# A change to a kernel

A Trainium2 kernel in raw Bass for eight cores. Each change is traced through the code before it is run; then its result is given, and at the end why.

## The inputs

From the reference program:

~~~python
kernel_name = 'mk_seq_preln_d1_jaxref_1024_ed2715'
def setup_inputs(seed: int = 0):
    np.random.seed(seed)
    _w = jnp.asarray
    def _L0_attn_setup():
        import jax, jax.numpy as jnp
        import numpy as np
        B, S, E, H = (2, 2048, 1024, 16)
        D = E // H
        key = jax.random.key(seed)
        ks = jax.random.split(key, 8)
        hidden_states = jax.random.normal(ks[0], (B, S, E), dtype=jnp.float32)
        Wq = jax.random.normal(ks[1], (E, E), dtype=jnp.float32) * 0.02
        Wk = jax.random.normal(ks[2], (E, E), dtype=jnp.float32) * 0.02
        Wv = jax.random.normal(ks[3], (E, E), dtype=jnp.float32) * 0.02
        bq = jnp.zeros((E,), jnp.float32)
        bk = jnp.zeros((E,), jnp.float32)
        bv = jnp.zeros((E,), jnp.float32)
        eye = jnp.eye(E, dtype=jnp.float32)
        Wfq = eye + jax.random.normal(ks[4], (E, E), dtype=jnp.float32) * 0.02
        Wfk = eye + jax.random.normal(ks[5], (E, E), dtype=jnp.float32) * 0.02
        bfq = jnp.zeros((E,), jnp.float32)
        bfk = jnp.zeros((E,), jnp.float32)
        return dict(hidden_states=hidden_states, Wq=Wq, bq=bq, Wk=Wk, bk=bk, Wv=Wv, bv=bv, Wfq=Wfq, bfq=bfq, Wfk=Wfk, bfk=bfk)
    _L0_attn_in = _L0_attn_setup()
    def _L0_ffn_setup():
        import jax, jax.numpy as jnp
        import numpy as np
        HIDDEN = 1024
        INNER = 4096
        def _weight_quant(w):
            scale = 1.0 / jnp.clip(jnp.mean(jnp.abs(w)), 1e-05)
            wq = jnp.clip(jnp.round(w * scale), -1.0, 1.0) / scale
            return w + jax.lax.stop_gradient(wq - w)
        def _act_quant(x):
            scale = 127.0 / jnp.clip(jnp.max(jnp.abs(x), axis=-1, keepdims=True), 1e-05)
            xq = jnp.clip(jnp.round(x * scale), -128.0, 127.0) / scale
            return x + jax.lax.stop_gradient(xq - x)
        def _bitlinear(x, w):
            return jnp.einsum('bsi,oi->bso', _act_quant(x), _weight_quant(w))
        key = jax.random.key(seed)
        k0, k1, k2, k3 = jax.random.split(key, 4)
        x = jax.random.normal(k0, (4, 2048, HIDDEN), dtype=jnp.float32)
        w_gate = jax.random.normal(k1, (INNER, HIDDEN), dtype=jnp.float32) / np.sqrt(HIDDEN)
        w_up = jax.random.normal(k2, (INNER, HIDDEN), dtype=jnp.float32) / np.sqrt(HIDDEN)
        w_down = jax.random.normal(k3, (HIDDEN, INNER), dtype=jnp.float32) / np.sqrt(INNER)
        return {'x': x, 'w_gate': w_gate, 'w_up': w_up, 'w_down': w_down}
    _L0_ffn_in = _L0_ffn_setup()
    _d = {
        "L0_attn_hidden_states": _L0_attn_in["hidden_states"],
        "L0_attn_Wq": _L0_attn_in["Wq"],
        "L0_attn_bq": _L0_attn_in["bq"],
        "L0_attn_Wk": _L0_attn_in["Wk"],
        "L0_attn_bk": _L0_attn_in["bk"],
        "L0_attn_Wv": _L0_attn_in["Wv"],
        "L0_attn_bv": _L0_attn_in["bv"],
        "L0_attn_Wfq": _L0_attn_in["Wfq"],
        "L0_attn_bfq": _L0_attn_in["bfq"],
        "L0_attn_Wfk": _L0_attn_in["Wfk"],
        "L0_attn_bfk": _L0_attn_in["bfk"],
        "L0_ffn_w_gate": _L0_ffn_in["w_gate"],
        "L0_ffn_w_up": _L0_ffn_in["w_up"],
        "L0_ffn_w_down": _L0_ffn_in["w_down"],
    }
    _x0 = _d["L0_attn_hidden_states"]
    _d["L0_attn_hidden_states"] = jax.random.normal(jax.random.fold_in(jax.random.key(seed), 1), (4, 4096, 1024), dtype=_x0.dtype)
    del _x0
    return _d
~~~

## The kernel

This version passes the check below. Parts that the changes do not touch are left out, as marked.

~~~python
import numpy as np
import ml_dtypes
import concourse.bass as bass
import concourse.mybir as mybir
from concourse.bass_utils import run_bass_kernel_spmd
from contextlib import ExitStack
F32 = mybir.dt.float32
F16 = mybir.dt.float16
BF16 = mybir.dt.bfloat16
I32 = mybir.dt.int32
F8 = mybir.dt.float8e4
AX = mybir.AxisListType.X
# ... lines 13 to 16 left out
CH = D // 128
# ... lines 18 to 21 left out
TQ = 16
# ... lines 23 to 27 left out
NE = 8
# ... lines 29 to 33 left out
NPRE = 3
LAG = 3
AD = 5
FD = 4
# ... lines 38 to 41 left out
    def wait_ge(self, name, value):
        if value <= self.met.get(name, 0):
            return
        self.met[name] = value
        if self.held:
            self.e.wait_ge(*self.held)
        self.held = (self.sems[name], value)
    def put(self, inst, done=None, by=1):
        if self.held:
            inst.wait_op(self.held[0], self.held[1], "sem-ge")
            self.held = None
        if done:
            inst.then_inc(self.sems[done], by)
        return inst
    def tick(self, inst, own):
        self.put(inst, own)
        self.n += 1
        return self.n
    def after(self, own, n):
        self.wait_ge(own, n)
SEMS = """
ids idh b8 bfk bfq bv dX0 dX1 dX2 dX3 dF4 dF5
dS0 dS1 dS2 dS3 dS4 dS5 dS6 dS7 dW0 dW1 dW2 dW3
dR013 dR014 dR015 dR113 dR114 dR115 dE0 dE1 dE2 dE3 dE4 dL0 dL1 dA dB0 dB1
dH0 dH1 dG00 dG01 dG02 dG10 dG11 dG12 dY0 dY1 dY2 dY3 dY4 dY5 dXone dYone
XT V CK BK K KV Q CQ MN ctx AT G U down
# ... lines 68 to 74 stand in the diff
                   dynamic_dma_scratch_size=1024)
    def ext(name, shape, dt=F32):
        return nc.dram_tensor(name, shape, dt, kind="ExternalInput")
    x_own, x_oth = ext("x_own", [NQ, D]), ext("x_oth", [NQ, D])
    w_in = {n: ext(n, [D, D]) for n in ("wk", "wfkT", "wvT", "wq", "wfqT")}
    bk8, bq8 = ext("bk8", [128, CH]), ext("bq8", [128, CH])
    b_in = {n: ext(n, [D]) for n in ("bfk", "bfq", "bv")}
    wg_in, wu_in = ext("wgT", [D, DI]), ext("wuT", [D, DI])
    wd_in = ext("wdT", [DI, D])
    id_b, id_h = ext("id_b", [128, 128], BF16), ext("id_h", [128, 128], F16)
    y_out = nc.dram_tensor("y", [NQ, D], F32, kind="ExternalOutput")
    s_eq = nc.dram_tensor("s_eq", [TQ * D, 128], BF16, kind="Internal")
    s_aq = nc.dram_tensor("s_aq", [TQ * D, 128], BF16, kind="Internal")
    s_hq = nc.dram_tensor("s_hq", [TQ * DI, 128], BF16, kind="Internal")
    top = [1152]
    def region(size):
# ... lines 91 to 135 left out
    vrb = [sb(f"vrb{k}", D, F32, o) for k, o in enumerate(
# ... lines 137 to 141 left out
    xTs = [sb(f"xT{k}", D, BF16, o) for k, o in enumerate(
        [rXT, rXT + 2048, rXT + 4096, rXT + 6144, rXT + 8192, rXT + 10240,
         rHQ, rHQ + 2048])]
    eqs = [sb(f"eq{k}", D, BF16, o) for k, o in enumerate(
# ... lines 146 to 186 left out
    def xh_of(i):
        return xhs[i % 2 if i < NE else 0]
    def xT_of(i):
        return xTs[i if i < NE else (i - NE) % 5]
# ... lines 191 to 194 left out
    S = {n: st.enter_context(nc.semaphore(n)) for n in SEMS}
# ... lines 196 to 209 left out
                w_in["wk"].ap()[h * 512:(h + 1) * 512,
                                b * 256:(b + 1) * 256]
                .rearrange("(j p) c -> p j c", p=128),
                lambda s: s.rearrange("p (j c) -> p j c", c=256),
                wnat3[:, 4 * h:4 * h + 4, b * 256:(b + 1) * 256])
    pieces = [rows("wvT", j, wv) for j in range(CH)]
    pieces += [rows("wfkT", j, wfT) for j in range(CH)]
    pieces += [block(b, h) for b in range(4) for h in range(2)]
    for j in range(CH):
        pieces += [rows("wq", j, wnat), rows("wfqT", j, wfT)]
    NC = len(pieces)
    NV = 24
    piece_no = {(c[0], c[1]): n for n, c in enumerate(pieces)}
    EARLY = (NV, NV + 1, NV + 2, NV + 4)
    def slot_of(n):
# ... lines 225 to 234 stand in the diff
    def unit_src(w, u):
        if w < 2:
            c, h = u // 2, u % 2
            return WI[w].ap()[c * 128:(c + 1) * 128, h * 2048:(h + 1) * 2048]
        return wd_in.ap()[u * 256:(u + 1) * 256, :].rearrange(
            "(c p) i -> p c i", p=128)
    def unit_dst(w, u):
        return (wg8, wu8, wd8)[w][:, u * 2048:(u + 1) * 2048]
    kept = list(range(16 - NRET, 16))
    rest = list(range(16 - NRET))
    units = [(1, 1, u) for u in rest + kept] + [(1, 0, u) for u in rest]
    units += [(2, 1, u) for u in kept] + [(1, 0, u) for u in kept]
    own = [(2, 1, u) for u in rest] + [(2, 0, u) for u in kept + rest]
    for u in range(NP1):
        own[4 * u + 3:4 * u + 3] = [(1, 2, u)]
    units += own
    NA = len(units)
    units += [(1, 2, u) for u in range(NP1, 16)] + [(2, 2, u) for u in range(16)]
    unit_no = {k: n for n, k in enumerate(units)}
    NU = len(units)
    cq_slot = {5 + m: m for m in range(9)}
    slot_q = {i: i - TQ for i in range(TQ, TKV - DEFER)}
    late_q = list(range(TQ - DEFER, TQ))
# ... lines 258 to 276 stand in the diff
    wslot_of, k = [], 0
    for n, (p_, w, u) in enumerate(units):
        if w < 2 and u in kept:
            wslot_of.append(None)
        else:
            if n == NA:
                k = 0
            wslot_of.append(k % (NWST if n < NA else NWF))
            k += 1
    prev_in_slot, loaded = {}, {}
    for n, s in enumerate(wslot_of):
        if s is None:
            loaded[n] = (f"dR{units[n][1]}{units[n][2]}", 16)
        else:
            same = [m for m in range(n) if wslot_of[m] == s]
# ... lines 292 to 295 left out
    scaled = {n: sum(1 for m in range(n + 1) if units[m][0] == 2)
              for n in range(NU)}
    order_of_scale = {1: 1, 0: 2, 2: 3}
    def wslot(n):
        s = wslot_of[n]
        if s is None:
            k = units[n][2] - 16 + NRET
            return keep[units[n][1]][:, k * 2048:(k + 1) * 2048]
        return wst[:, s * 2048:(s + 1) * 2048]
    def start_unit(q, n):
        p_, w, u = units[n]
        dst = wslot(n)
        if w == 2:
            dst = dst.rearrange("p (c i) -> p c i", i=D)
        if wslot_of[n] is None:
            if w == 0:
                q.wait_ge("BK", 2)
# ... lines 313 to 318 stand in the diff
    seq = [("V", i) for i in range(4, NE)] + [("CK", m) for m in range(CH)]
    seq += ["BK", ("K", 0), ("K", 1)]
    for i in range(TKV):
        if i >= NE:
            seq.append(("V", i))
        if i in slot_q:
            seq.append(("Q", slot_q[i]))
        if i in cq_slot:
            seq.append(("CQ", cq_slot[i]))
        if i == TKV - 1:
            seq.append(("Q", late_q[0]))
        elif i:
            seq.append(("K", i + 1))
    seq.append(("Q", late_q[1]))
    seq.append(("Q", late_q[2]))
    bank_of = {k: n % 2 for n, k in enumerate(seq)}
    bank_of["Q", late_q[3]], bank_of["Q", late_q[4]] = 0, 2
    def raw_done(i):
        return ("VRv", 1) if i == 2 else ("VRa", i + 1 if i < 2 else i)
# ... lines 338 to 358 left out
    def aq_done(t):
        return f"dB{t % 2}", 16 * ((t - AD) // 2 + 1)
    def eld_done(t):
        return f"dL{t % 2}", 16 * (t // 2 + 1)
    def ctx_bank(t, part):
        return KB[part] if t <= FD + 1 else (KB[0], T, KB[0])[part]
    def downs(t):
        return () if t < FD else range(FD - LAG + 1) if t == FD else (t - LAG,)
    lg1 = lg[:, D:2 * D]
    lq_at = {t: lg1 for t in range(TQ - DEFER + 1)}
    lq_at[late_q[1]] = lg[:, 0:D]
    lq_at[late_q[2]] = hmid[:, 2 * D:3 * D]
    lq_at[late_q[3]] = lg1
    lq_at[late_q[4]] = hmid[:, 3 * D:4 * D]
    def xsrc(i):
        t, src = (i, x_oth) if i < TQ else (i - TQ, x_own)
        return src.ap()[t * 128:(t + 1) * 128, :]
    def tensor(e):
# ... lines 377 to 387 stand in the diff
                                    start=(c == 0), stop=(c == CH - 1)),
                           key[0] if h == 1 and c == CH - 1 else None)
        def x_lhs(i):
            x = xT_of(i)
            return lambda c: x[:, c * 128:c * 128 + 128]
        def col_lhs(m):
            return lambda c: wnat[:, c * D + m * 128:c * D + m * 128 + 128]
        def bias_sum(k, b):
            pe.wait_ge("bsum", CH * (k + 1))
            pe.wait_ge(*free[b])
            for h in range(2):
                pe.put(e.matmul(AB[b][:, 512 * h:512 * h + 512], ones[...],
                                bacc[:, 512 * h:512 * h + 512], start=True,
                                stop=True), "BK" if h else None)
        def transposes(i, out):
# ... lines 403 to 408 left out
        def v4(i, j):
            pe.wait_ge("XTe", i + 1)
            pe.wait_ge(*cast_of("wvT", j))
            for h in range(2):
                pe.put(e.matmul(
                    ps[:, 1024 * i + 512 * h:1024 * i + 512 * h + 512],
                    xT_of(i)[:, j * 128:j * 128 + 128],
                    wv[:, j * D + 512 * h:j * D + 512 * h + 512],
                    start=(j == 0), stop=(j == CH - 1)),
                    "V" if h == 1 and j == CH - 1 else None)
        def xt(i):
            pe.wait_ge(*t_free[0])
            transposes(i, Tb)
            t_free[0] = ("XTe", i + 1)
        def kv(i):
            s = i % 2
            pe.wait_ge("VRv", 1)
            pe.wait_ge(*raw_done(3))
            pe.wait_ge("VC", i + 1)
            for pr in range(NPAIR):
                pe.put(e.matmul(
                    KB[pr // 3][:, PSTR * (pr % 3):PSTR * (pr % 3) + 129],
                    ek[:, s * D + pr * 128:s * D + pr * 128 + 128],
                    vst[:, s * 1040 + pr * PSTR:s * 1040 + pr * PSTR + 129],
                    start=(i == 0 and pr % 3 == 0),
                    stop=(i == TKV - 1 and pr in (2, 5, 7))),
                    "KV" if pr == NPAIR - 1 else None)
        def k_(i):
            pe.wait_ge("XTe", i + 1)
# ... lines 438 to 447 stand in the diff
        def mean(w):
            pe.wait_ge("msum", order_of_scale[w])
            pe.wait_ge(*t_free[0])
            pe.put(e.matmul(T[:, 0:1], ones[...], msum[:, w:w + 1], start=True,
                            stop=True), "MN")
            t_free[0] = ("mean", order_of_scale[w])
        x_in = [9.9, 12.9, 16.3, 21.1]
        w_in_at = [9.8, 11.4, 14.6, 16.2, 19.4, 21.0, 22.6, 24.2]
        order4 = [(x_in[i] - 1.4, i, -1) for i in range(4)]
        order4 += [(max(x_in[i], w_in_at[j]), i, j) for i in range(4)
                   for j in range(CH)]
# ... lines 459 to 471 stand in the diff
            for j in (2 * (m // 2), 2 * (m // 2) + 1):
                pe.wait_ge(*cast_of("wk", j))
            product(("CK", m), col_lhs(m), wfT, cke_done(m))
        bias_sum(0, bank_of["BK"])
        free[bank_of["BK"]] = ("BKe", 1)
        k_(0)
        k_(1)
        for i in range(TKV):
            if i == NE:
                kv(i - 1)
            if i >= NE:
                v_(i)
            if i in slot_q:
                q_(slot_q[i])
            if i in cq_slot:
                m = cq_slot[i]
                if m < 8:
                    pe.wait_ge(*cast_of("wq", 7))
                    pe.wait_ge(*cast_of("wfqT", 7))
                    product(("CQ", m), col_lhs(m), wfT, ("CQe", m + 1))
                else:
                    bias_sum(1, bank_of["CQ", m])
                    free[bank_of["CQ", m]] = ("CQe", m + 1)
            if i in mean_at:
                mean(mean_at[i])
            if i == TKV - 1:
                q_(late_q[0])
            elif i:
                k_(i + 1)
            if i >= NE:
                kv(i)
            elif i:
                kv(i - 1)
            if NE <= i + 2 < TKV:
                xt(i + 2)
        q_(late_q[1])
        def ctx(t, part, bank):
# ... lines 509 to 512 left out
            for k, pr in enumerate(prs):
# ... lines 514 to 519 left out
        def aq_transposes(t):
            pe.wait_ge(*t_free[0])
            pe.wait_ge("idh", 16)
            pe.wait_ge("aq16", t + 1)
            for c in range(CH):
                pe.put(e.transpose(Th[:, c * 128:(c + 1) * 128],
                                   aq16[:, c * 128:(c + 1) * 128], identh[...]),
                       "AT" if c == CH - 1 else None)
            t_free[0] = ("aqT", t + 1)
        def down(t, h):
            if t:
                pe.wait_ge("y", 2 * (t - 1) + h + 1)
            else:
                pe.wait_ge("cm", 3 * (FD + 1) + 2 + h)
# ... lines 534 to 555 left out
        aq_transposes(0)
        ctx(1, 0, KB[0])
        for t in range(TQ):
            if 0 < t <= FD:
                pe.wait_ge("cm", 3 * t + 3)
                for k in range(3):
                    ctx(t + 1, k, KB[k])
            for oc in range(8):
                b = oc % 2
                k = 8 * t + oc
                if k < 2:
                    pe.wait_ge("TQ", late_q[3] + 1)
                else:
                    pe.wait_ge("silu", k - 1)
                if t < AD:
                    pe.wait_ge("aqT", t + 1)
                else:
# ... lines 573 to 584 stand in the diff
                        pe.wait_ge("TQ", late_q[4] + 1)
                        ctx(t + 1, 1, KB[1])
                        ctx(t + 1, 2, KB[2])
                    else:
                        pe.wait_ge("cm", 3 * t + 3)
                        ctx(t + 1, 0, KB[0])
                        pe.wait_ge(*t_free[0])
                        ctx(t + 1, 1, T)
                        t_free[0] = ("cm", 3 * (t + 1) + 2)
# ... lines 594 to 601 stand in the diff
        for t in range(TQ - LAG, TQ):
            down(t, 0)
            down(t, 1)
    def sync(e):
        sp = Queue(e, S)
        def load(sem, out, in_):
            sp.put(e.dma_start(out, in_), sem, 16)
        def load_x(i):
            if i >= 4:
                sp.wait_ge("XH", i - 3)
            load(x_done(i)[0], xr[:, (i % 4) * D:(i % 4 + 1) * D], xsrc(i))
        def load_bias(n, dst):
            load(n, dst[...], b_in[n].ap().rearrange("(a d) -> a d", a=1)
                 .broadcast_to([128, D]))
        def load_piece(n):
            if n >= 8:
                sp.wait_ge(*cast_at[n - 8])
            load(f"dS{n % 8}", pieces[n][3](slot_of(n)), pieces[n][2])
# ... lines 620 to 630 left out
        for i in range(4, NE):
# ... lines 632 to 635 left out
        for n in range(8, NV):
# ... lines 637 to 640 left out
        for n in range(NV, NV + 8):
            load_piece(n)
        def load_xf(t):
# ... lines 644 to 647 left out
            elif k < 4:
                sp.wait_ge("XH", TKV - 3 + k)
            elif k < NXF:
# ... lines 651 to 654 left out
        for i in range(TKV):
            if i < 2:
                for n in range(NV + 8 + 4 * i, NV + 12 + 4 * i):
# ... lines 658 to 660 left out
            if i == NE:
# ... lines 662 to 666 left out
            elif i >= TKV - 4:
# ... lines 668 to 671 left out
        def load_eld(t):
            if t >= 2:
                sp.wait_ge("ctx", 3 * (t - 2) + 3)
            elif t == 1:
# ... lines 676 to 684 left out
        def aq_move(t):
            sp.wait_ge("aqb", t - AD + 1)
# ... lines 687 to 692 left out
            sp.wait_ge("dA", 16 * (t - AD + 1))
# ... lines 694 to 707 left out
        def hq_back(t):
            for h in range(2):
                if t >= 3:
                    sp.wait_ge("down", 2 * (t - 3) + 2)
                if t == 2 and h == 0:
                    sp.wait_ge(*y_done(1))
                sp.wait_ge("Q", TQ)
                sp.wait_ge("EQ", TQ - 1)
                for k in range(NEQ):
                    sp.wait_ge(*eqs_done(TQ - 1 - k))
                sp.wait_ge(f"dH{h}", 16 * (t + 1))
                b, o = hqT_at(t, 16 * h)
                sp.put(e.dma_start(b[:, o:o + 2048], hq_rows(t, h),
                                   transpose=True), f"dG{h}{t % 3}", 16)
        load_eld(0)
        for n in range(NA, NA + NWF):
            start_unit(sp, n)
        load_eld(1)
        load_xf(4)
        load_xf(5)
        for t in range(TQ):
            if t + 2 < TQ:
                load_eld(t + 2)
            if t == 0:
# ... lines 732 to 742 stand in the diff
                load_xf(NXF)
            if NXF < t + 2 < TQ:
                load_xf(t + 2)
            if t == FD + 1:
                hq_back(2)
            if t > FD:
                hq_back(t - 2)
            if AD <= t + 1 < TQ:
                aq_move(t + 1)
        hq_back(TQ - 2)
        hq_out(TQ - 1)
        hq_back(TQ - 1)
        for t in range(TQ - 1 - LAG, TQ):
            store_y(t)
        for t in range(TQ - NXF, TQ):
            sp.wait_ge(*y_done(t))
        sp.put(e.nop())
    def vector(e):
        v = Queue(e, S)
        def cast(n):
            name, j, _, view, out = pieces[n]
            v.wait_ge(f"dS{n % 8}", 16 * (n // 8 + 1))
            if n >= NV:
                v.wait_ge("BK", 1)
            v.put(e.tensor_copy(out, view(slot_of(n))), "castv")
        def stats(i):
            s = i % 4
            v.wait_ge(*x_done(i))
            for h in range(2):
                k = v.tick(e.bn_stats(
                    bnst[:, s * 12 + 6 * h:s * 12 + 6 * h + 6],
                    xr[:, s * D + 512 * h:s * D + 512 * h + 512]), "dve")
            v.after("dve", k)
            v.put(e.bn_aggr(mv[:, 2 * s:2 * s + 2],
                            bnst[:, s * 12:s * 12 + 12]), "mv")
        def x_hat(i):
            s = i % 4
            v.wait_ge("r", i + 1)
            if i >= NE:
                v.wait_ge("XT", i)
            elif i >= 2:
                v.wait_ge("XT", i - 1)
            v.put(e.tensor_scalar(
                xh_of(i)[...], xr[:, s * D:(s + 1) * D], mv[:, 2 * s:2 * s + 1],
                rr[:, s:s + 1], op0=ALU.subtract, op1=ALU.mult), "XH")
        def xt_out(i):
            v.wait_ge("XT", i + 1)
            v.put(e.tensor_copy(xT_of(i)[...], bank4(i) if i < 4 else Tb), "XTe")
# ... lines 791 to 800 left out
        def tq(t):
# ... lines 802 to 805 left out
            elif t == late_q[1]:
                v.wait_ge("EK", TKV)
            elif t == late_q[3]:
# ... lines 809 to 821 left out
        def cqe(m):
# ... lines 823 to 827 left out
            else:
                v.wait_ge("BK", 2)
                v.wait_ge("bfq", 16)
                v.put(e.tensor_tensor(bqc[...], bqc[...], b, op=ALU.add), "CQe")
        def mean1(w):
            v.wait_ge("unit", unit_no[1, w, 15] + 1)
            v.put(e.reduce_sum(msum[:, w:w + 1], absc[:, 16 * w:16 * w + 16],
                               axis=AX), "msum")
# ... lines 836 to 846 left out
        def bias_row(k, j):
            v.wait_ge("b8", 32)
            v.wait_ge(*cast_of(("wfkT", "wfqT")[k], j))
# ... lines 850 to 852 left out
                inst = e.scalar_tensor_tensor(bacc[...], w, b, bacc[...],
                                              op0=ALU.mult, op1=ALU.add)
            else:
                if k:
                    v.wait_ge("BK", 1)
                inst = e.tensor_scalar(bacc[...], w, b, None, op0=ALU.mult)
            v.put(inst, "bsum")
        def rz_(i):
            v.wait_ge("EK", i + 1)
            v.put(e.reciprocal(rz[:, i % 2:i % 2 + 1], zk[:, i % 2:i % 2 + 1]),
                  "rz")
        v.put(e.memset(ones[...], 1.0), "memset")
        v.put(e.memset(cst[:, 0:1], EPS), "memset")
        v.put(e.memset(cst[:, 1:2], -ROUND32), "memset")
        v.put(e.memset(kvs[...], 0.0), "memset")
# ... lines 868 to 893 stand in the diff
            cast(n)
        cke(0)
        bias_row(0, 0)
        bias_row(0, 1)
        cast(20)
        cke(2)
        bias_row(0, 2)
        bias_row(0, 3)
        cast(22)
        cke(4)
        bias_row(0, 4)
        bias_row(0, 5)
        cke(6)
        bias_row(0, 6)
        bias_row(0, 7)
        v.wait_ge("bfk", 16)
        v.wait_ge("BK", 1)
# ... lines 911 to 917 stand in the diff
        tk(1)
        cast(NV + 4)
        for i in range(TKV):
            if i:
                rz_(i)
            if NE <= i + 2 < TKV:
# ... lines 924 to 930 stand in the diff
            if i in mean_at:
                mean1(mean_at[i])
                mean2(mean_at[i])
            if i in slot_q:
                tq(slot_q[i])
                mq(slot_q[i])
            if i in cq_slot:
                cqe(cq_slot[i])
            if 0 < i < TKV - 1:
                tk(i + 1)
            if NE <= i + 2 < TKV:
                xt_out(i + 2)
            if i - 5 in range(CH):
                bias_row(1, i - 5)
        tq(late_q[0])
# ... lines 946 to 957 left out
        def ctx(t, part, bank):
# ... lines 959 to 974 left out
            v.wait_ge("xb", t + 1)
# ... lines 976 to 1014 left out
        def ln2c(t):
            s = 8 * (t % 2)
            v.wait_ge("xc", t + 1)
            k = v.tick(e.tensor_reduce(l2[:, s + 1:s + 2], tmp[...], axis=AX,
                                       op=ALU.max, apply_absolute_value=True),
                       "dve")
            v.after("dve", k)
            if t:
                v.wait_ge("r2", t)
            else:
                v.wait_ge("r2a", 1)
            v.put(e.tensor_scalar(
                l2[:, s + 2:s + 3], l2[:, s + 1:s + 2], l2[:, s:s + 1], EPS,
                op0=ALU.mult, op1=ALU.max), "mxr")
            v.wait_ge("mxr", t + 1)
            k = v.tick(e.reciprocal(l2[:, s + 3:s + 4], l2[:, s + 2:s + 3]),
                       "dve")
            v.after("dve", k)
            v.put(e.tensor_scalar(
                l2[:, s + 4:s + 5], l2[:, s + 3:s + 4], l2[:, s:s + 1], 127.0,
                op0=ALU.mult, op1=ALU.mult), "f2")
            v.wait_ge("deq", 2)
            for k in range(2):
                v.put(e.tensor_scalar(
                    l2[:, s + 5 + k:s + 6 + k], l2[:, s + 2:s + 3],
                    msum[:, 8 + k:9 + k], None, op0=ALU.mult), "sgu")
        def aqt(t):
            s = t % 2
            v.wait_ge("AT", t + 1)
            v.put(e.tensor_scalar(aqT[:, s * D:(s + 1) * D], Th, -ROUND16, None,
                                  op0=ALU.add), "aqT")
        def aq_row(t):
            v.wait_ge("aq16", t + 1)
            v.put(e.tensor_scalar(aq16[...].bitcast(BF16), aq16[...], -ROUND16,
                                  None, op0=ALU.add), "aqb")
# ... lines 1050 to 1057 stand in the diff
        mq(late_q[2])
        tq(late_q[4])
        mq(late_q[3])
        mq(late_q[4])
        def y_(t, h):
            x2 = xf(t, 512 * h, 512 * h + 512)
            d = 8 * (t % 8)
            if h == 0:
                v.wait_ge("hc", t + 1)
                v.wait_ge("deq", 3)
                k = v.tick(e.tensor_scalar(
                    hsc[:, d + 3:d + 4], hsc[:, d + 1:d + 2], msum[:, 10:11],
                    None, op0=ALU.mult), "dve")
                v.after("dve", k)
            v.wait_ge("down", 2 * t + h + 1)
            v.put(e.scalar_tensor_tensor(
                x2, KB[1 + h], hsc[:, d + 3:d + 4], x2, op0=ALU.mult,
                op1=ALU.add), "y")
        def h_(t, oc):
# ... lines 1077 to 1083 left out
            elif k > 1:
# ... lines 1085 to 1091 left out
                v.put(e.tensor_reduce(
                    hmx[:, s2 + k:s2 + k + 1], hmid[:, D * k:D * k + D],
                    axis=AX, op=ALU.max, apply_absolute_value=True), "hmx")
        def h_scale(t):
            s, s2 = 8 * (t % 8), 4 * (t % 2)
            v.wait_ge("hmx", 4 * t + 4)
            k = v.tick(e.tensor_reduce(hsc[:, s:s + 1], hmx[:, s2:s2 + 4],
                                       axis=AX, op=ALU.max), "dve")
            v.after("dve", k)
            v.put(e.tensor_scalar(hsc[:, s + 1:s + 2], hsc[:, s:s + 1], EPS,
                                  1.0 / 127.0, op0=ALU.max, op1=ALU.mult), "hc")
            v.wait_ge("hc", t + 1)
            v.put(e.reciprocal(hsc[:, s + 2:s + 3], hsc[:, s + 1:s + 2]), "hs")
        for t in range(TQ):
            if 0 < t <= FD:
                for k in range(3):
# ... lines 1108 to 1116 stand in the diff
                        ctx(t + 1, 0, ctx_bank(t + 1, 0))
# ... lines 1118 to 1135 stand in the diff
        for t in range(TQ - LAG, TQ):
            y_(t, 0)
            y_(t, 1)
    def scalar(e):
        a = Queue(e, S)
        last_junk = [0]
        def rstd(i):
            s = i % 4
            a.wait_ge("memset", 4)
            a.wait_ge("mv", i + 1)
            k = a.tick(e.activation(lnv[:, s:s + 1], mv[:, 2 * s + 1:2 * s + 2],
                                    ACTF.Ln, bias=cst[:, 0:1], scale=1.0), "act")
            a.after("act", k)
            a.put(e.activation(rr[:, s:s + 1], lnv[:, s:s + 1], ACTF.Exp,
                               bias=0.0, scale=-0.5), "r")
        def cast(n):
            name, j, _, view, out = pieces[n]
            a.wait_ge(f"dS{n % 8}", 16 * (n // 8 + 1))
            if n >= NV:
                a.wait_ge("BK", 1)
            a.put(e.activation(out, view(slot_of(n)), ACTF.Copy, bias=0.0,
                               scale=1.0), "casta")
# ... lines 1158 to 1164 stand in the diff
            a.wait_ge("CK", m + 1)
            a.put(e.activation(wck[:, m * D:(m + 1) * D], AB[bank_of["CK", m]],
                               ACTF.Copy, bias=0.0, scale=1.0), "CKa")
        def unit(n):
            p_, w, u = units[n]
            b = wslot(n)
            if p_ == 1:
                k = 16 * w + u
                a.wait_ge(*loaded[n])
                if wslot_of[n] is None and last_junk[0]:
                    a.wait_ge("unit", last_junk[0])
                a.put(e.activation(
                    junk[...] if wslot_of[n] is None else b, b, ACTF.Abs,
                    bias=0.0, scale=1.0, accum_out=absc[:, k:k + 1],
                    saturate=False), "unit")
                if wslot_of[n] is None:
                    last_junk[0] = n + 1
                return
            a.wait_ge("usc", scaled[n])
            if w == 0 and u == 16 - NRET:
                a.wait_ge("BK", 2)
# ... lines 1186 to 1198 stand in the diff
        cast(3)
        rstd(3)
# ... lines 1201 to 1215 stand in the diff
        cast(19)
        cke(1)
        cast(21)
        cke(3)
        cast(23)
        unit(0)
        cke(5)
        unit(1)
        cke(7)
        unit(2)
        def ek_(i):
            a.wait_ge("MK", i + 1)
            if i >= 2:
                a.wait_ge("KV", i - 1)
            a.put(e.activation(
# ... lines 1231 to 1233 left out
        def ve(i):
            s = i % 2
            b = vraw(i) if i < NE else AB[bank_of["V", i]]
            o = vst[:, s * 1040:(s + 1) * 1040].rearrange(
                "p (c k) -> p c k", k=PSTR)
            if i < NE:
                a.wait_ge(*raw_done(i))
            else:
                a.wait_ge("V", i + 1)
# ... lines 1243 to 1248 left out
            a.put(e.activation(
# ... lines 1250 to 1252 left out
                scale=1.0), "VC")
        def eq_(t):
# ... lines 1255 to 1257 left out
            else:
                a.wait_ge("BK", 2)
            a.wait_ge("MQ", t + 1)
            a.put(e.activation(
                eq_buf(t)[...], lq_at[t], ACTF.Exp,
                bias=nm[:, 2 + t % 6:3 + t % 6], scale=1.0), "EQ")
            if t <= TQ - DEFER:
                a.wait_ge("EQ", t + 1)
                store_eq(a, t)
        def tail_unit(k):
            unit(NA + k)
            start_unit(a, NA + k + NWF)
        ek_(0)
        ve(0)
        ek_(1)
        for i in range(TKV):
            us = slot_units[i]
# ... lines 1275 to 1286 stand in the diff
            if NE <= i + 3 < TKV:
                rstd(i + 3)
            if i in slot_q:
                eq_(slot_q[i])
            for n in us[1:2]:
                unit(n)
            if 0 < i < TKV - 1:
                ek_(i + 1)
            for n in us[2:]:
                unit(n)
        tail_unit(0)
        a.wait_ge("KV", TKV)
        a.wait_ge("memset", 4)
        for b in (1, 2):
            npr = 3 if b < 2 else 2
# ... lines 1302 to 1322 left out
        def aq(t):
            s = 8 * (t % 2)
            a.wait_ge("f2", t + 1)
            if t > AD:
                a.wait_ge("dA", 16 * (t - AD))
            elif t:
# ... lines 1329 to 1335 left out
        def silu_(t, oc):
# ... lines 1337 to 1340 left out
            elif n == 2:
# ... lines 1342 to 1348 left out
        def hq_(t, g):
            if t:
                a.wait_ge(f"dH{g // 2}", 16 * t)
            else:
                a.wait_ge("EQ", TQ - 1)
            a.wait_ge("hr", 4 * t + g + 1)
            a.put(e.activation(
                hqs[:, g * D:(g + 1) * D], hmid[:, g * D:(g + 1) * D],
                ACTF.Copy, bias=-ROUND32, scale=1.0), "hq")
        for t in range(TQ):
            us = ffn_units.get(t, {})
            for oc in range(8):
                if 0 < t <= FD and oc < 2:
                    hq_(t - 1, 2 * oc)
                    silu_(t, oc)
# ... lines 1364 to 1370 stand in the diff
                    if us[oc] + NWF < NU:
                        start_unit(a, us[oc] + NWF)
            if t >= FD:
                for g in range(4):
                    hq_(t, g)
    def gpsimd(e):
        g = Queue(e, S)
        def unit(n):
            p_, w, u = units[n]
            if p_ == 1:
                return
            b = wslot(n)
            if wslot_of[n] is None:
                g.wait_ge("unit", unit_no[1, w, u] + 1)
            else:
                g.wait_ge(*loaded[n])
            g.wait_ge("scale", order_of_scale[w])
            g.put(e.tensor_scalar(b, b, msum[:, 4 + w:5 + w], ROUND32,
                                  op0=ALU.mult, op1=ALU.add), "usc")
        def x_bias(t):
            g.wait_ge("bv", 16)
            g.wait_ge(*x2in_done(t))
            g.put(e.tensor_tensor(xf(t), xf(t), bvb[...], op=ALU.add), "xb")
        def h_round(t, k):
            o = hmid[:, k * D:(k + 1) * D]
            s = 8 * (t % 8) + 2
# ... lines 1397 to 1402 stand in the diff
        x_bias(0)
        x_bias(1)
        for t in range(TQ):
            if t:
                for k in range(4):
                    h_round(t - 1, k)
            if t + 2 < TQ:
                x_bias(t + 2)
            for n in ffn_units.get(t, {}).values():
                unit(n)
        for k in range(4):
            h_round(TQ - 1, k)
    with nc.Block() as blk:
        blk.tensor(tensor)
        blk.vector(vector)
# ... lines 1418 to 1422 left out
def _layouts(inputs):
# ... lines 1424 to 1426 left out
    B, S, _ = hs.shape
    half = S // 2
    base = {
# ... lines 1430 to 1433 left out
        "wfqT": np.ascontiguousarray(f32("L0_attn_Wfq").T),
# ... lines 1435 to 1446 left out
    for c in range(2 * B):
# ... lines 1448 to 1451 left out
        maps.append(m)
    return maps
def kernel(**inputs):
    nc = build_nc()
    res = run_bass_kernel_spmd(nc, _layouts(inputs), core_ids=list(range(8)))
    B, S, E = inputs["L0_attn_hidden_states"].shape
# ... lines 1458 to 1463 left out
~~~

## The check

Each version is built for the chip and then run in the instruction-level simulator with its race detector on. The run must end, and the outputs must be finite and agree with the reference within bounds. A version can fail by a data race, a semaphore race, a deadlock, NaN or inf, wrong values, a read of memory that it has not written, or a refusal by the build. The simulator fills memory that was never written with NaN and refuses most reads of bytes that still belong to an earlier tile. The race detector takes semaphore waits and drains, with what follows from them, as order. Queue order serves between TensorE's matmuls and transposes, except in the row-tile case below; on another engine it does not order a compute instruction's write after an earlier compute instruction's read, whatever the distance. It also counts as data races, when nothing orders them, two engines on one PSUM bank and 32-partition quadrant, reads included; two matmuls from different row tiles of one tiling mode into one bank and quadrant; and two Pool instructions in which different Q7 cores both read or both write the same 16 partitions, the cores being counted from each operand's start partition. A wait on an engine's compute instruction covers its earlier compute instructions. Most reads of SBUF or PSUM bytes last written under another tensor's name are refused, padding included.

## Change 1, to the kernel above

~~~diff
--- before.py
+++ after.py
@@ -68,7 +68,7 @@
 dve memset mv XH XTe VRv CKv castv TK MK TQ MQ rz CQe BKe msum mean scale
 deq kvsv rden cm x2 mv2 xc r2 mxr f2 sgu aqT h hmx hs hc y
 aqb bsum act r r2a VRa CKa casta EK VE VC EQ unit kvsa aq16 silu hq
-xb usc hr
+xb usc hr castp
 """.split()
 def build_nc():
     nc = bass.Bass("TRN2", target_bir_lowering=False,
@@ -225,10 +225,14 @@
         return stage[:, (n % 8) * D:(n % 8 + 1) * D]
     def on_dve(n):
         return n >= 8 and (n % 2 == 0 if n < NV else n % 4 != 3)
+    def cast_by(n):
+        if n >= NV and n % 4 == 1:
+            return "castp"
+        return "castv" if on_dve(n) else "casta"
     cast_at = {}
     for n in range(NC):
-        k = "castv" if on_dve(n) else "casta"
-        cast_at[n] = (k, 1 + sum(1 for m in range(n) if on_dve(m) == on_dve(n)))
+        k = cast_by(n)
+        cast_at[n] = (k, 1 + sum(1 for m in range(n) if cast_by(m) == k))
     def cast_of(name, j):
         return cast_at[piece_no[name, j]]
     WI = [wg_in, wu_in, wd_in]
@@ -258,19 +262,20 @@
     slot_len = [4 + (4 if i >= NE else 0) +
                 (4 if i in cq_slot or TQ <= i < TKV - DEFER else 0)
                 for i in range(TKV - 2)]
+    slot_share = [0 if i < 4 else l / 2 if i < NE else l
+                  for i, l in enumerate(slot_len)]
     slot_units = {i: [] for i in range(TKV)}
     for n in range(NPRE, NA):
-        want = sum(slot_len[:4]) + (n + 1 - NPRE) * sum(slot_len[4:]) / (
-            NA - NPRE)
+        want = (n + 1 - NPRE) * sum(slot_share) / (NA - NPRE)
         slot_units[next(i for i in range(TKV - 2) if sum(
-            slot_len[:i + 1]) >= want - 1e-6)].append(n)
+            slot_share[:i + 1]) >= want - 1e-6)].append(n)
     slot_of_unit = {n: i for i, l in slot_units.items() for n in l}
     mean_at = {slot_of_unit[unit_no[1, w, 15]] + 2: w for w in range(2)}
     ffn_units = {}
     n1 = NA
     n1 += NTAIL
-    for t, at_oc in enumerate([(1, 2, 3, 5, 6, 7), (2, 3, 4, 5, 6, 7),
-                               (3, 4, 5, 6, 7), (2, 3, 4, 5, 6, 7), (2, 3, 4, 5, 6)]):
+    for t, at_oc in enumerate([(1, 2, 3, 4, 5, 6, 7), (2, 3, 4, 5, 6), (2, 3, 4, 5, 6, 7),
+                               (2, 3, 4, 5, 6, 7), (2, 3, 4, 5)]):
         ffn_units[t] = {oc: n1 + k for k, oc in enumerate(at_oc)}
         n1 += len(at_oc)
     assert n1 == NU
@@ -313,6 +318,7 @@
             else:
                 q.wait_ge(*cast_at[NC - 1])
                 q.wait_ge(*cast_at[NC - 2])
+                q.wait_ge(*cast_at[NC - 3])
         elif prev_in_slot[n] is not None:
             q.wait_ge("unit", prev_in_slot[n] + 1)
         q.put(q.e.dma_start(dst, unit_src(w, u)), loaded[n][0], 16)
@@ -377,11 +383,13 @@
         pe = Queue(e, S)
         free = [raw_done(0), raw_done(1), ("cm", 3)]
         t_free = [raw_done(2)]
-        def product(key, lhs, rhs, freed):
+        def product(key, lhs, rhs, freed, row=None):
             b = bank_of[key]
             pe.wait_ge(*free[b])
             free[b] = freed
             for h in range(2):
+                if h == 1 and row:
+                    xt(row)
                 for c in range(CH):
                     pe.put(e.matmul(AB[b][:, 512 * h:512 * h + 512], lhs(c),
                                     rhs[:, c * D + 512 * h:c * D + 512 * h + 512],
@@ -438,10 +446,10 @@
             pe.wait_ge(*cke_done(7))
             pe.wait_ge(*cke_done(6))
             product(("K", i), x_lhs(i), wck, ("TK", i + 1))
-        def v_(i):
+        def v_(i, row=None):
             pe.wait_ge("XTe", i + 1)
             product(("V", i), x_lhs(i), wv,
-                    raw_done(i) if i < NE else ("VC", i + 1))
+                    raw_done(i) if i < NE else ("VC", i + 1), row)
         def q_(t):
             pe.wait_ge("CQe", 8)
             product(("Q", t), x_lhs(TQ + t), wcq, ("TQ", t + 1))
@@ -459,13 +467,17 @@
         for _, i, j in sorted(order4):
             if j < 0:
                 transposes(i, bank4(i))
-            else:
+            elif j < 6:
                 v4(i, j)
+        for i in (2, 0, 1, 3):
+            v4(i, 6)
+        v4(2, 7)
+        v4(0, 7)
+        v4(1, 7)
         xt(4)
+        v4(3, 7)
         for i in range(4, NE):
-            if i + 1 < NE:
-                xt(i + 1)
-            v_(i)
+            v_(i, i + 1 if i + 1 < NE else None)
         for m in range(CH):
             for j in (7, 6):
                 pe.wait_ge(*cast_of("wfkT", j))
@@ -573,12 +585,14 @@
                     pe.wait_ge(*aq_done(t))
                 pe.wait_ge("unit", last_w + 1)
                 half(t, oc, G[b], wg8, "G")
+                if t + 1 < AD and oc == 7:
+                    aq_transposes(t + 1)
                 if k < 2:
                     pe.wait_ge("TQ", late_q[2] + 1)
                 else:
                     pe.wait_ge("h", k - 1)
                 half(t, oc, U[b], wu8, "U")
-                if t == 2 and oc == 2:
+                if t == 2 and oc == 0:
                     mean(2)
                 if oc == 0 and (t == 0 or FD < t < TQ - 1):
                     if t == 0:
@@ -594,8 +608,6 @@
                 if FD < t < TQ - 1 and oc == 1:
                     pe.wait_ge("cm", 3 * (t + 1) + 1)
                     ctx(t + 1, 2, KB[0])
-                if t + 1 < AD and oc == 6:
-                    aq_transposes(t + 1)
             for d in downs(t):
                 down(d, 0)
                 down(d, 1)
@@ -732,11 +744,12 @@
                 for k in late_q[1:]:
                     sp.wait_ge("EQ", k + 1)
                     store_eq(sp, k)
-            else:
+            if t == FD:
+                hq_back(1)
+            if t:
                 hq_out(t - 1)
-            if t == FD:
+            if t == FD - 1:
                 hq_back(0)
-                hq_back(1)
             for d in downs(t - 1):
                 store_y(d)
             if t == 2:
@@ -868,26 +881,23 @@
         stats(0)
         x_hat(0)
         stats(1)
+        xt_out(0)
         x_hat(1)
-        xt_out(0)
+        xt_out(1)
         stats(2)
-        xt_out(1)
         x_hat(2)
         xt_out(2)
         stats(3)
         x_hat(3)
         xt_out(3)
         stats(4)
-        stats(5)
         x_hat(4)
-        x_hat(5)
-        v.wait_ge("V", 3)
+        v.wait_ge("V", 1)
         v.put(e.tensor_copy(vraw(2), ps[:, 2048:3072]), "VRv")
         xt_out(4)
         for i in range(5, NE):
-            if i + 1 < NE:
-                stats(i + 1)
-                x_hat(i + 1)
+            stats(i)
+            x_hat(i)
             xt_out(i)
             cast(2 * i - 2)
         for n in (14, 16, 18):
@@ -911,7 +921,6 @@
         v.put(e.tensor_tensor(bkc[...], bkc[...], AB[bank_of["BK"]],
                               op=ALU.add), "BKe")
         cast(NV)
-        cast(NV + 1)
         tk(0)
         cast(NV + 2)
         rz_(0)
@@ -924,7 +933,7 @@
                 x_hat(i + 2)
             if i < 4:
                 for n in range(NV + 4 * i, NV + 4 * i + 4):
-                    if n not in EARLY and on_dve(n):
+                    if n not in EARLY and cast_by(n) == "castv":
                         cast(n)
             if NE <= i + 3 < TKV:
                 stats(i + 3)
@@ -1050,8 +1059,8 @@
         for p in range(3):
             ctx(0, p, KB[p])
         ln2a(0)
+        ln2c(0)
         tq(late_q[2])
-        ln2c(0)
         tq(late_q[3])
         mq(late_q[1])
         aqt(0)
@@ -1108,9 +1117,7 @@
                     ctx(t + 1, k, ctx_bank(t + 1, k))
             for oc in range(8):
                 h_(t, oc)
-                if t == 2 and oc == 1:
-                    mean1(2)
-                if t == 2 and oc == 2:
+                if t == 2 and oc == 0:
                     mean2(2)
                 if t + 1 < TQ:
                     if oc == 0 and not 0 < t <= FD:
@@ -1118,18 +1125,19 @@
                         ctx(t + 1, 1, ctx_bank(t + 1, 1))
                     if oc == 1 and not 0 < t <= FD:
                         ctx(t + 1, 2, ctx_bank(t + 1, 2))
-                    d = 1 if 0 < t <= FD else 0
-                    if oc == 2 - d:
+                    if oc == 2:
                         ln2a(t + 1)
-                    if oc == 3 - d:
+                    if oc == 3:
                         ln2b(t + 1)
-                    if oc == 4 - d:
+                    if oc == 4:
                         ln2c(t + 1)
                     if oc == 6 and t + 1 < AD:
                         aqt(t + 1)
                     elif oc == 6:
                         aq_row(t + 1)
             h_scale(t)
+            if t == 1:
+                mean1(2)
             for d in downs(t):
                 y_(d, 0)
                 y_(d, 1)
@@ -1158,7 +1166,7 @@
         def v_raw(i):
             b = (ps[:, 1024 * i:1024 * i + 1024] if i < 4 else
                  AB[bank_of["V", i]])
-            a.wait_ge("V", i + 1)
+            a.wait_ge("V", i + 2 if i < 2 else i + 1)
             a.put(e.activation(vraw(i), b, ACTF.Copy, bias=0.0, scale=1.0),
                   "VRa")
         def cke(m):
@@ -1186,13 +1194,14 @@
             if w == 1 and u == 16 - NRET:
                 a.wait_ge(*cast_at[NC - 1])
                 a.wait_ge(*cast_at[NC - 2])
+                a.wait_ge(*cast_at[NC - 3])
             if w == 2 and u == 0:
                 a.wait_ge("Q", TQ)
             a.put(e.activation(unit_dst(w, u), b, ACTF.Sign, bias=cst[:, 1:2],
                                scale=1.0, saturate=False), "unit")
         rstd(0)
+        rstd(1)
         cast(0)
-        rstd(1)
         cast(1)
         rstd(2)
         cast(2)
@@ -1201,15 +1210,13 @@
         for n in range(4, 8):
             cast(n)
         rstd(4)
-        rstd(5)
         v_raw(0)
         v_raw(1)
         v_raw(3)
         for i in range(5, NE):
-            if i + 1 < NE:
-                rstd(i + 1)
+            rstd(i)
+            v_raw(i - 1)
             cast(2 * i - 1)
-            v_raw(i - 1)
         cast(15)
         cast(17)
         v_raw(NE - 1)
@@ -1275,12 +1282,12 @@
             if i:
                 ve(i)
             for w in (1, 0):
-                if i == (14, 4)[w]:
+                if i == (14, 7)[w]:
                     for u in kept:
                         start_unit(a, unit_no[1, w, u])
             if i < 4:
                 for n in range(NV + 4 * i, NV + 4 * i + 4):
-                    if n not in EARLY and not on_dve(n):
+                    if cast_by(n) == "casta":
                         cast(n)
             for n in us[0:1]:
                 unit(n)
@@ -1364,7 +1371,7 @@
                     hq_(t - 1, 2 * oc + 1)
                 else:
                     silu_(t, oc)
-                if t + 1 < TQ and oc == (4 if 0 < t <= FD else 5):
+                if t + 1 < TQ and oc == 5:
                     aq(t + 1)
                 if oc in us:
                     unit(us[oc])
@@ -1397,6 +1404,14 @@
             g.wait_ge("hs", t + 1)
             g.put(e.tensor_scalar(o, o, hsc[:, s:s + 1], ROUND32, op0=ALU.mult,
                                   op1=ALU.add), "hr")
+        def cast(n):
+            name, j, _, view, out = pieces[n]
+            g.wait_ge(f"dS{n % 8}", 16 * (n // 8 + 1))
+            g.wait_ge("BK", 1)
+            g.put(e.tensor_copy(out, view(slot_of(n))), "castp")
+        for n in range(NV, NC):
+            if cast_by(n) == "castp":
+                cast(n)
         for i in range(TKV):
             for n in slot_units[i]:
                 unit(n)
~~~

### Trace

1. Hunks in order.
 - The semaphore list gains `castp`.
 - `cast_by(n)` sends pieces with n >= NV and n % 4 == 1 to `castp`. `cast_at` counts per caster.
 - `slot_share` shifts units to later slots; `ffn_units` is re-laid.
 - `start_unit` gains a wait on `cast_at[NC - 3]`.
 - `product`/`v_` take `row` and place `xt(row)` between the two halves.
 - The first-four V products are reordered for j = 6 and 7 (PSUM `ps`, `T`).
 - The PE FFN loop moves `aq_transposes` and `mean(2)`.
 - SP moves `hq_back(0)`/`hq_back(1)`.
 - DVE startup is reordered, `cast(NV + 1)` goes, `ln2c(0)` moves, `mean1(2)`/`mean2(2)` move, ln2 steps move by one oc.
 - ACT: `v_raw` waits, rstd/cast order, a third wait in `unit`, kept loads at i = 7, the EARLY test is dropped, `aq` moves.
 - Pool: new `cast`, run before all units.

2. Who casts what. Pieces are 8 wvT, 8 wfkT, 8 blocks, then 16 alternating wq/wfqT, so NC = 40 and NV = 24. Piece 24 is wq 0, 25 is wfqT 0, 26 is wq 1, 27 is wfqT 1. `castp` takes 25, 29, 33, 37, which are wfqT rows 0, 2, 4, 6. `casta` takes 27, 31, 35, 39 (wfqT 1, 3, 5, 7). `castv` takes the even ones (wq). Before, 25, 29, 33, 37 had `n % 4 != 3` and so were castv.
 Emission order against `cast_at`: DVE emits 8, 10, 12, 14, 16, 18, 20, 22, 24, 26, 28, then 30 to 38; ACT emits 0-7, 9, 11 to 23, 27, 31, 35, 39; Pool emits 25, 29, 33, 37. All rise, so every count names its own cast. EARLY's 25 is skipped by DVE and emitted by Pool, so no piece is cast twice or not at all.

3. Is the Pool cast legal, and is its destination free? It copies SBUF stage to SBUF, no PSUM. It waits `dS{n % 8}` at 16*(n//8+1), piece 25 being dS1 >= 64. `g.wait_ge("BK", 1)` follows the CK products in TensorE order, and BK itself waits bsum = CH, so the `bias_row(0, j)` reads are done as well. Stage reuse: `load_piece(33)` waits `cast_at[25]` = castp 1, and piece 37 waits castp 2. The writing side is sound.

4. Who reads those rows? `bias_row(1, j)` waits `cast_of("wfqT", j)`, which resolves to castp for even j: covered. The kept loads and `unit` of w = 1 read no row of wfT; they now wait NC-1, NC-2, NC-3, that is casta, castv and castp 4: covered. The other reader is TensorE:
 `pe.wait_ge(*cast_of("wq", 7))`, `pe.wait_ge(*cast_of("wfqT", 7))`, `product(("CQ", m), col_lhs(m), wfT, ("CQe", m + 1))`.
 These resolve to pieces 38 (castv) and 39 (casta). Neither is castp. `product` reads `rhs[:, c * D + 512 * h ...]` for c = 0..7, so rows 4 and 6 of wfT, written by Pool as pieces 33 and 37, are read. In the earlier version castv of 38 covered them, being later on the same queue.

5. Is there another path from castp 3 and 4 to PE before CQ 0 at i = 5?
 - SP: piece 38 is issued after piece 37, which waited castp 2 (piece 29). That orders rows 0 and 2 only. Rows 4 and 6 would be waited on by loads 41 and 45, which do not exist.
 - DVE: `bias_row(1, 0)` comes at the end of i = 5 and needs castp 1; `bias_row(1, 4)` and `bias_row(1, 6)` come at i = 9 and 11.
 - ACT: the kept loads of w = 1 (`(14, 7)[1]` = 7) wait castp 4 at i = 7, after the i = 5 work.
 - Pool usc: pass-2 units follow the casts, but shares are 2 for slot 4 and 4 for slots 5 to 7, against roughly 4 per unit, so by slot 5 only one or two pass-1 units have run, and `unit` on Pool returns for p_ == 1.
 - PE's own waits up to i = 5 (XTe, TK, VC, MK through ACT, VRv, VRa) come from work already placed before these.
 No path exists. CQ 0 reads wfT rows 4 and 6 with nothing ordering the Pool writes. The Trainium skill's overview page says engines run in parallel and meet only through semaphores.

6. Could something stop the run earlier? V counts: v4(2,7) gives V = 1, v4(0,7) gives 2, v4(1,7) gives 3, v4(3,7) gives 4. DVE's copy of region 2 waits 1; `v_raw(0)` waits 2, `v_raw(1)` 3, `v_raw(3)` 4. All agree.
 `xt(4)` waits VRv 1 and XH 5. `x_hat(4)` needs r 5, from `rstd(4)` after cast 7, which depends on no V. No cycle.

7. First four rows. `stats(1)` precedes `xt_out(0)`, so `rstd(1)` ahead of `cast(0)` on ACT gets mv 2. `xt_out(1)` needs PE past v4(0,1), hence cast 1, which waits no later DVE work. `stats(2)` then feeds `rstd(2)` after cast 1. `xt_out(3)` needs casts up to 4; `rstd(3)` before them needs `stats(3)`, already issued. These proceed.

8. Rows 5 to 7. v_(4) half 0, then `xt(5)` needs `x_hat(5)`, r 6, `rstd(5)` after `v_raw(3)` (V 4): met. `v_raw(4)` waits V 5 from v_(4) half 1. `rstd(6)` follows it and `cast(9)`; `xt(6)` sits in v_(5), whose bank 1 needs VRa 2. v_(6) needs VRa 4 = `raw_done(4)`, matching the count 0, 1, 3, 4. Row 7 is the same one step on. Transposes go to T, not to the open AB bank.

9. FFN moves. `aq_transposes(t+1)` at oc 7 needs aq16 from ACT at oc 5, which needs f2 from `ln2c` at oc 4. DVE's `aqt` at oc 6 waits AT, and PE reaches it after G of oc 7, needing silu of oc 5 only; U of oc 7 comes after. No cycle. `ffn_units` totals 7+5+6+6+4 = 28, as before. `hqT_at` and the NP1 value are left out, so `hq_back`'s buffers and `mean1(2)`'s timing are not fully checkable; nothing printed contradicts them.

10. Weighing: step 5 is a missing edge on every schedule. Even where Pool finishes early, the race detector sees an unordered Pool write and TensorE read of wfT at the first CQ product, before anything in the FFN. Stale wfkT rows would make wrong values, but the race is reported first. The forecast is a data race between the Pool casts of wfqT 4 and 6 and the CQ matmuls.

Verdict before the run: it fails with a data race (chance of passing: 5 in 100).

### Result

The version failed with a data race.

~~~text
RaceCondition: Single-core race (core 0)
READ(wfT_66) without proper synchronization with prior op WRITE(wfT_66) which is Pool instruction #7, but this READ is only synchronized with Pool instructions through #6.
Prior Instruction I-7805 :  PL TensorCopy wait:S[dS1]>=80 out=[dt.bfloat16@wfT_66_set+4096:[[8192, 128], [1, 1024]]] in=[dt.float32@stage_68_set+1024:[[8192, 128], [1, 1024]]]  update:S[castp]++1
Current Instruction I-598 :  PE Matmult out=[dt.float32@ps_set+1024:[[4096, 128], [1, 512]]] in=[dt.bfloat16@wfT_66_set+4096:[[8192, 128], [1, 512]], dt.bfloat16@wnat_65_set+4096:[[8192, 128], [1, 128]]] start_tensor_calc=False stop_tensor_calc=False tile_size=(128, 128) tile_position=(0, 0) 
~~~

## Trying a fix

Steps 4 and 5 found it. The write on dS1 >= 80 is piece 33, castp 3, wfqT row 4 at offset 4096; the CQ matmul reads it ordered only through Pool #6. TensorE needs castp 4, which also covers row 6, before the CQ products.

~~~diff
--- before.py
+++ after.py
@@ -501,4 +501,5 @@
                     pe.wait_ge(*cast_of("wq", 7))
                     pe.wait_ge(*cast_of("wfqT", 7))
+                    pe.wait_ge(*cast_of("wfqT", 6))
                     product(("CQ", m), col_lhs(m), wfT, ("CQe", m + 1))
                 else:
~~~

Piece 37 is castp 4, the last Pool cast, so the added wait covers all four even rows of wfqT before CQ 0. Pool runs these casts before any unit, needing only BK 1 and loads issued by SP's i = 1, so no cycle arises. The remaining risk is a fault hidden behind this one, chiefly in the moved FFN steps: the earlier hq_back(0), or buffers set up in left-out lines. Chance of passing: 80 in 100.

The patched version passed the check.

The run confirms that the one added wait on castp 4 closes the race and makes no cycle; a pass in the simulator is not a run on a chip. The patch cures the fault and keeps the whole change. TensorE may now also wait for the Pool casts before the first CQ product, an order those reads need. The FFN moves passed only together with the rest, so no run tested one of them alone.

## Why change 1 failed

The rule that decides the case is the checker's: a wait on an engine's compute instruction covers that engine's earlier compute instructions, with what follows from their own waits, and gives no order with work on another engine that no such chain reaches. In the passing kernel the moved casts were on DVE, and the wait for piece 38, later on that queue, covered them. A chip is exposed too: the Trainium skill's overview page calls unsynced access to the same memory a real hazard. No run here shows a wrong result on a chip.

The trace in hindsight. Steps 4 and 5 decided it: the two CQ waits name castv and casta, and no other path brings castp 3 to TensorE before CQ 0. The message bears out that row 4 is not ordered; row 6 is not named by it, so that part is from the code.

Step 7 is false in one phrase: after "casts up to 4" it says "`rstd(3)` before them", but `cast(3)` is issued before `rstd(3)`; of casts 0 to 4 only cast 4 follows it. The conclusion there stands.

Step 5's count of "only one or two pass-1 units" by slot 5 leaves out units 0 to 2, which ACT runs before the loop. They are pass-1 units too, for which Pool's `unit` returns at once, so they bring no path from the Pool casts and the conclusion stands.

Step 6's XH 5 wait rests on the left-out body of `transposes`, and step 9 left `hqT_at` and NP1 open; the patched version, which keeps those changes, passes the check with them.

To carry over. When casts of one buffer are split over another engine, list each reader's waits and check that they reach, directly or through a chain of other waits, the last cast of the bytes it reads on every engine now writing them; a wait for the last piece no longer by itself covers pieces cast elsewhere.
